# A change to a kernel

A Trainium2 kernel in raw Bass for eight cores. Each change is traced through the code before it is run; then its result is given, and at the end why.

## The inputs

From the reference program:

~~~python
kernel_name = 'mk_recurrent_d1_jaxref_2048_9c1908'
def setup_inputs(seed: int = 0):
    np.random.seed(seed)
    _w = jnp.asarray
    def _L0_attn_setup():
        import jax, jax.numpy as jnp
        import numpy as np
        B, T, FEATS, HEAD = (2, 2048, 2048, 16)
        DIM_HEAD = FEATS // HEAD
        EPS = float(jnp.finfo(jnp.float32).eps)
        def _rms_norm(u, g):
            return u * jax.lax.rsqrt(jnp.mean(u * u, axis=-1, keepdims=True) + EPS) * g
        key = jax.random.key(seed)
        kx, kw = jax.random.split(key)
        x = jax.random.normal(kx, (B, T, FEATS), dtype=jnp.float32)
        W = jax.random.normal(kw, (FEATS, FEATS), dtype=jnp.float32) / np.sqrt(FEATS)
        g1 = jnp.ones((DIM_HEAD,), dtype=jnp.float32)
        g2 = jnp.ones((DIM_HEAD,), dtype=jnp.float32)
        g3 = jnp.ones((DIM_HEAD,), dtype=jnp.float32)
        return {'x': x, 'W': W, 'g1': g1, 'g2': g2, 'g3': g3}
    _L0_attn_in = _L0_attn_setup()
    def _L0_ffn_setup():
        import jax, jax.numpy as jnp
        import numpy as np
        HIDDEN = 2048
        INTER = 8192
        B, S = (4, 1024)
        def _qmatmul(x, w_int8, scale):
            y = jnp.einsum('bsh,ho->bso', x, w_int8.astype(x.dtype))
            return y * scale
        key = jax.random.key(seed)
        ks = jax.random.split(key, 7)
        x = jax.random.normal(ks[0], (B, S, HIDDEN), dtype=jnp.float32)
        w_gate = jax.random.randint(ks[1], (HIDDEN, INTER), -128, 128, dtype=jnp.int32).astype(jnp.int8)
        w_up = jax.random.randint(ks[2], (HIDDEN, INTER), -128, 128, dtype=jnp.int32).astype(jnp.int8)
        w_down = jax.random.randint(ks[3], (INTER, HIDDEN), -128, 128, dtype=jnp.int32).astype(jnp.int8)
        s_gate = jax.random.uniform(ks[4], (INTER,), dtype=jnp.float32) * 0.02 + 0.001
        s_up = jax.random.uniform(ks[5], (INTER,), dtype=jnp.float32) * 0.02 + 0.001
        s_down = jax.random.uniform(ks[6], (HIDDEN,), dtype=jnp.float32) * 0.02 + 0.001
        return {'x': x, 'w_gate': w_gate, 'w_up': w_up, 'w_down': w_down, 's_gate': s_gate, 's_up': s_up, 's_down': s_down}
    _L0_ffn_in = _L0_ffn_setup()
    _d = {
        "L0_attn_x": _L0_attn_in["x"],
        "L0_attn_W": _L0_attn_in["W"],
        "L0_attn_g1": _L0_attn_in["g1"],
        "L0_attn_g2": _L0_attn_in["g2"],
        "L0_attn_g3": _L0_attn_in["g3"],
        "L0_ffn_w_gate": _L0_ffn_in["w_gate"],
        "L0_ffn_w_up": _L0_ffn_in["w_up"],
        "L0_ffn_w_down": _L0_ffn_in["w_down"],
        "L0_ffn_s_gate": _L0_ffn_in["s_gate"],
        "L0_ffn_s_up": _L0_ffn_in["s_up"],
        "L0_ffn_s_down": _L0_ffn_in["s_down"],
    }
    _x0 = _d["L0_attn_x"]
    _d["L0_attn_x"] = jax.random.normal(jax.random.fold_in(jax.random.key(seed), 1), (4, 2048, 2048), dtype=_x0.dtype)
    del _x0
    return _d
~~~

## The kernel

This version passes the check below. Parts that the changes do not touch are left out, as marked.

~~~python
import numpy as np
import ml_dtypes
import concourse.bass as bass
import concourse.mybir as mybir
from concourse.bass_utils import run_bass_kernel_spmd
from contextlib import ExitStack
F32 = mybir.dt.float32
BF16 = mybir.dt.bfloat16
I8 = mybir.dt.int8
AF = mybir.ActivationFunctionType
AX = mybir.AxisListType
ALU = mybir.AluOpType
KB = 1024
NTB = 16
NH = 16
NT = 2048
NC = 2048
# ... lines 18 to 25 stand in the diff
    "cs_done", "cs_copied", "s_all", "rs_set", "sel_set", "f_high", "f_set", "f_turned", "frow_set", "f_spread", "fbc_set", "z_set", "y_done", "y_set",
    "early_gate", "early_up", "early_tanh", "early_gated", "early_fused",
# ... lines 28 to 31 left out
def build():
    nc = bass.Bass("TRN2", target_bir_lowering=False)
    x_in = nc.dram_tensor("x_in", [NT, NC], F32, kind="ExternalInput")
# ... lines 35 to 39 left out
    wgu_in = nc.dram_tensor("wgu_in", [64, 128, 2, 16, 128], I8, kind="ExternalInput")
# ... lines 41 to 48 left out
    def sb(name, shape, dtype, off):
        return nc.alloc_sbuf_tensor_at(name, shape, dtype, offset=base + off)
    xnT_lo = sb("xnT_lo", [128, 16, 1024], BF16, 0)
    rn = sb("rn", [128, 16, 2048], BF16, 32 * KB)
    whT = sb("whT", [128, 16, 2048], BF16, 96 * KB)
    E = sb("E", [128, 24, 1024], BF16, 96 * KB)
    fuse_a = sb("fuse_a", [128, 4, 1024], BF16, 192 * KB)
# ... lines 56 to 61 stand in the diff
    sd_bc = sb("sd_bc", [128, 2048], F32, 0)
    xr_t = [sb(f"xr_t{i}", [128, 512], F32, 8 * KB + i * 2 * KB) for i in range(4)]
    s_sb = [sb(f"s_sb{i}", [128, 512], BF16, 16 * KB + i * KB) for i in range(4)]
    dsc = [sb(f"dsc{i}", [128, 512], F32, 20 * KB + i * 2 * KB) for i in range(2)]
# ... lines 66 to 79 stand in the diff
        (160, 164, 168, 172, 128, 132, 136, 140, 104))]
    w_sq = [sb(f"w_sq{i}", [128, 512], F32, 203 * KB + i * 2 * KB) for i in range(2)]
    s_stage = [sb(f"s_stage{i}", [128, 2048], BF16, 96 * KB + i * 4 * KB) for i in range(2)]
    sml = 200 * KB
    gv = sb("gv", [128, 4], F32, sml + 64)
    ln_part = [sb(f"ln_part{i}", [128, 4, 6], F32, sml + 640 + 128 * i) for i in range(2)]
# ... lines 86 to 88 left out
    S2 = [sb(f"S2_{i}", [128, 16], F32, sml + 320 + 64 * i) for i in range(2)]
# ... lines 90 to 94 left out
    eps = sb("eps", [128, 2], F32, sml + 32)
    rmsS = [sb(f"rmsS{i}", [128, 4], F32, sml + 896 + 32 * i) for i in range(2)]
    rsv = [sb(f"rsv{i}", [128, 8], F32, sml + 960 + 32 * i) for i in range(2)]
    sgv = sb("sgv", [128, 64], F32, sml + 1024)
    suv = sb("suv", [128, 64], F32, sml + 1280)
    ident = sb("ident", [128, 128], BF16, sml + 1536)
# ... lines 101 to 111 stand in the diff
        wd_ld = [ctx.enter_context(nc.semaphore(f"wd_in{i}")) for i in range(8)]
        xr_ld = [ctx.enter_context(nc.semaphore(f"xr_in{i}")) for i in range(4)]
# ... lines 114 to 118 left out
        UNITS = ([(tb, q) for q in range(4) for tb in range(4)]
                 + [(tb, q) for tb in range(4, 14) for q in range(4)]
# ... lines 121 to 132 stand in the diff
        def slot_of(s):
            if s < 16:
# ... lines 135 to 138 left out
        EARLY = 20
        Y_SLOT = (8, 9, 10, 11, 12, 13, 14, 15, 16, 17, 19, 20, 22, 23)
        FILL = (1, 1, 3, 1, 3, 3, 3, 3, 2, 2, 2, 2, 1, 1, 1, 1, 1, 1, 0, 0, 0, 0, 0, 0)
        FILL_0 = (3,) * 16 + (4,) + (2,) * 6 + (0,)
# ... lines 143 to 150 stand in the diff
            if blk < 4:
                return fuse_a[:, blk, :]
            if blk < 6:
# ... lines 154 to 162 stand in the diff
                return rn[:, 2 * min(fc, 7) + half, 1024:2048]
            return ws[fc - 7 if fc else 8][:, 1024 * half:1024 * (half + 1)]
        @block.tensor
        def pe(t):
# ... lines 167 to 187 stand in the diff
                for k in range(16):
                    if tb == 0 and k % 8 == 0:
                        t.wait_ge(wt_ld[2 * q + k // 8], 16)
                    lhsT = (xnT_lo[:, k, 128 * tb:128 * (tb + 1)] if tb < 8
                            else xnT_t[tb % 2][:, k, :])
                    mm = t.matmul(PS[:, pofs:pofs + 512], lhsT,
# ... lines 194 to 201 stand in the diff
                    t.wait_ge(sem["z_set"], 16 * h + row + 1)
                if m == 0:
                    t.wait_ge(sem["fbc_set"], h + 1)
                mm = t.matmul(PS[:, 3072 + 512 * n:3584 + 512 * n],
                              rn[:, h, 128 * row_block(row):128 * (row_block(row) + 1)],
                              E[:, e_slot(h, row), 512 * n:512 * (n + 1)],
# ... lines 208 to 231 stand in the diff
                              start=(k == 0), stop=(k == 15))
                if m == 15:
                    mm.then_inc(sem["early_gate"], 1)
                elif m == 31:
                    mm.then_inc(sem["early_up"], 1)
            def y_row(h, row):
                for n in range(2):
                    y_matmul(h, 2 * row + n)
            def turn_f(h):
                t.wait_ge(sem["f_set"], h + 1)
                t.wait_ge(sem["early_fused"], h + 2)
                t.matmul(PS[0:16, 2560:2688], f_hl[:, :], ident[:, :],
                         start=True, stop=True).then_inc(sem["f_turned"], 1)
            def spread_f(h):
                t.wait_ge(sem["frow_set"], h + 1)
                if h >= 1:
# ... lines 248 to 253 stand in the diff
                mm.then_inc(sem["f_spread"], 1)
            t.wait_ge(sem["consts_set"], 3)
            for h in range(NH):
                t.wait_ge(sem["rnTq_set"], h + 1)
                fill = 0
# ... lines 259 to 266 stand in the diff
                    for n in range(2):
                        mm = t.matmul(
                            PS[:, 1024 * (s % 2) + 512 * n:1024 * (s % 2) + 512 * (n + 1)],
# ... lines 270 to 272 left out
                    mm.then_inc(sem["att_done"], 1)
                    if h >= 1:
# ... lines 275 to 283 left out
                        if s in Y_SLOT:
                            y_row(h - 1, Y_SLOT.index(s))
                    else:
# ... lines 287 to 297 stand in the diff
                            mm.then_inc(sem["cs_done"], 1)
            t.wait_ge(sem["exp_done"], SLOTS * NH)
            y_row(NH - 2, 14)
            y_row(NH - 2, 15)
            for m in range(32):
                if m == 4:
                    turn_f(NH - 1)
                elif m == 12:
                    spread_f(NH - 1)
# ... lines 307 to 317 stand in the diff
                if tb == 1:
                    t.wait_ge(sem["early_fused"], EARLY)
                elif tb >= 2:
                    t.wait_ge(sem["s_staged"], tb - 1)
                for fc in WS_ORDER:
                    if tb == 0:
# ... lines 324 to 326 left out
                        if fc == 15:
                            t.wait_ge(sem["y_set"], NH)
                    lhsT = rn[:, fc, 128 * tb:128 * (tb + 1)]
                    for n in range(4):
                        mm = t.matmul(
                            PS[:, pofs + 512 * n:pofs + 512 * (n + 1)],
# ... lines 333 to 350 stand in the diff
                             start=(k == 0), stop=(k == 15))
                for k in range(16):
                    mm = t.matmul(PS[:, pg + 512:pg + 1024], w[:, 1, k, :],
                                  xnT_lo[:, k, 512 * half:512 * (half + 1)],
                                  start=(k == 0), stop=(k == 15))
                mm.then_inc(sem["gu_done"], 1)
            for oc in range(4):
                for q in range(12):
                    grp = 16 * oc + q
# ... lines 360 to 370 stand in the diff
                        if rt == 7:
                            mm.then_inc(sem["dn_group"], 1)
                for rt in range(8):
                    for q in range(12, 16):
                        grp = 16 * oc + q
# ... lines 376 to 384 stand in the diff
                        if q == 15:
                            mm.then_inc(sem["dn_done"], 1)
                        elif rt == 7:
                            mm.then_inc(sem["dn_group"], 1)
        @block.vector
        def dve(v):
            def gains():
                v.wait_ge(sem["small_in"], 112)
                v.tensor_mul(gv[:, 2:3], gv[:, 0:1], gv[:, 1:2]).then_inc(sem["gq_set"], 1)
                v.wait_ge(sem["gq_set"], 1)
                v.tensor_scalar_mul(gv[:, 2:3], gv[:, 2:3], 0.08838834764831843).then_inc(sem["gq_set"], 1)
# ... lines 396 to 403 left out
                v.tensor_scalar(shift[:, 0:1], shift[:, 0:1], -(128.0 ** 0.5), 64.0,
                                ALU.mult, ALU.add).then_inc(sem["shift_set"], 1)
                v.wait_ge(sem["shift_set"], 1)
                v.tensor_scalar_min(shift[:, 1:2], shift[:, 0:1], 0.0).then_inc(sem["shift_set"], 1)
                v.tensor_scalar_mul(hsg[:, :], sgv[:, 0:16], 0.5).then_inc(sem["gq_set"], 1)
# ... lines 409 to 425 stand in the diff
                             bass.AP(w_sq[i % 2], 0, [[512, 128], [128, 4], [1, 128]]),
                             axis=AX.X).then_inc(sem["w_red"], 1)
            def norm(i):
                tb, q = UNITS[i]
                v.wait_ge(sem["w_rs"], 2 * i + 2)
                v.tensor_tensor(
                    bass.AP(rn, 4 * q * 2048 + tb * 128, [[32768, 128], [2048, 4], [1, 128]]),
                    bass.AP(PS, unit_bank(i), [[4096, 128], [128, 4], [1, 128]]),
                    bass.AP(rsv[i % 2], 0, [[8, 128], [1, 4], [0, 128]]),
# ... lines 435 to 447 stand in the diff
                                    gv[:, 2:3]).then_inc(sem["rnTq_set"], 1)
            def row_sums(h):
                v.wait_ge(sem["exp_done"], SLOTS * (h + 1))
                v.wait_ge(sem["cs_copied"], h + 1)
                v.tensor_add(Sc[:, :], S1[h % 2][:, :], S2[h % 2][:, :]).then_inc(sem["s_all"], 1)
# ... lines 453 to 461 left out
            def rows_of_f(h):
# ... lines 463 to 465 left out
                v.tensor_copy(frow[:, :], PS[0:16, 2560:2688]).then_inc(sem["frow_set"], 1)
            def keep_f(h):
# ... lines 468 to 470 left out
                v.tensor_copy(f_bc[:, :], PS[:, 3072:4096]).then_inc(sem["fbc_set"], 1)
            def scale_row(h, row):
# ... lines 473 to 475 left out
                v.scalar_tensor_tensor(
                    E[:, e_slot(h, row), :], f_bc[:, :], rS[h % 2][:, rb:rb + 1],
                    E[:, e_slot(h, row), :], ALU.add, ALU.mult).then_inc(sem["z_set"], 1)
            def result(h):
# ... lines 480 to 503 stand in the diff
                            ALU.add).then_inc(sem["sel_set"], 1)
            for h in range(NH):
# ... lines 506 to 522 left out
                if h >= 1:
# ... lines 524 to 526 left out
                    for row in range(12, 15):
                        scale_row(h - 1, row)
                else:
# ... lines 530 to 536 stand in the diff
                    early_product(1)
            row_sums(NH - 1)
            result(NH - 2)
            rows_of_f(NH - 1)
# ... lines 541 to 550 stand in the diff
            result(NH - 1)
            for tb in range(8):
                v.wait_ge(sem["s_done"], tb + 1)
                if tb >= 2:
# ... lines 555 to 566 stand in the diff
                    fuse_at(blk)[:, 512 * half:512 * (half + 1)], PS[:, pu:pu + 512],
                    suv[:, blk:blk + 1], silu_t[u % 2][:, :],
                    ALU.mult, ALU.mult).then_inc(sem["fuse_set"], 1)
            v.wait_ge(sem["sd_in"], 16)
            def scale_bank(i):
                oc, rt = divmod(i, 8)
# ... lines 573 to 579 stand in the diff
                v.wait_ge(sem["dn_silu"], i + 1)
                v.wait_ge(sb_ld[i % 4], 16 * (i // 4 + 1))
                v.tensor_tensor(dsc[i % 2][:, :], dsl[i % 2][:, :], s_sb[i % 4][:, :],
                                ALU.mult).then_inc(sem["dn_gated"], 1)
# ... lines 584 to 587 left out
                v.tensor_tensor(outs_t[i % 2][:, :], dsc[i % 2][:, :], xr_t[i % 4][:, :],
                                ALU.add).then_inc(sem["dn_out"], 1)
# ... lines 590 to 596 left out
        def act(s):
# ... lines 598 to 602 left out
            s.dma_start(out=gr2[:, :], in_=bass.AP(g2_in, 0, [[0, 128], [1, 128]])).then_inc(sem["small_in"], 16)
# ... lines 604 to 609 stand in the diff
                s.activation(sc[:, 0:1], mv[:, 1:2], AF.Ln, bias=eps[:, 0:1],
                             scale=1.0).then_inc(sem["ln_rstd"], 1)
                s.wait_ge(sem["ln_rstd"], 3 * tb + 1)
                s.activation(sc[:, 0:1], sc[:, 0:1], AF.Exp, bias=0.0,
                             scale=-0.5).then_inc(sem["ln_rstd"], 1)
                s.wait_ge(sem["ln_rstd"], 3 * tb + 2)
# ... lines 616 to 624 stand in the diff
                if i >= 2:
                    s.wait_ge(sem["rn_set"], i - 1)
                s.activation(rsv[i % 2][:, 0:4], rmsS[i % 2][:, :], AF.Ln, bias=eps[:, 1:2],
                             scale=1.0).then_inc(sem["w_rs"], 1)
                s.wait_ge(sem["w_rs"], 2 * i + 1)
# ... lines 630 to 665 stand in the diff
                for sl in range(SLOTS):
# ... lines 667 to 669 left out
                    if first:
                        dst, total = scores, S2[h % 2][:, rb:rb + 1]
                    else:
                        dst, total = E[:, e_slot(h, (rb + 8) % 16), :], S1[h % 2][:, rb:rb + 1]
                    s.activation(dst, scores, AF.Exp, bias=shift[:, 1:2], scale=1.0,
                                 accum_out=total).then_inc(sem["exp_done"], 1)
                    if h == 0 and sl in (6, 16):
# ... lines 677 to 687 stand in the diff
                s.activation(silu_t[u % 2][:, :], PS[:, pg:pg + 512], AF.Silu,
                             bias=0.0, scale=sgv[:, blk:blk + 1]).then_inc(sem["silu_set"], 1)
            for i in range(32):
# ... lines 691 to 693 left out
                s.activation(dsl[i % 2][:, :], dsc[i % 2][:, :], AF.Silu,
# ... lines 695 to 709 stand in the diff
            turn(0)
            for h in range(1, NH):
# ... lines 712 to 714 left out
            for tb in range(8):
                y.wait_ge(sem["s_staged"], tb + 1)
                y.dma_start(out=s_dram[128 * tb:128 * (tb + 1), :],
# ... lines 718 to 724 stand in the diff
                oc, rt = divmod(i, 8)
# ... lines 726 to 733 left out
            for i in range(32):
                oc, rt = divmod(i, 8)
# ... lines 736 to 743 left out
        def pool(g):
# ... lines 745 to 751 stand in the diff
                    g.wait_ge(wt_ld[i - 3], 16)
                g.dma_start(out=whT[:, 8 * kh:8 * kh + 8, 512 * q:512 * (q + 1)],
                            in_=wt_in[1024 * kh:1024 * (kh + 1),
                                      512 * q:512 * (q + 1)].rearrange(
                                "(k p) c -> p k c", k=8)).then_inc(wt_ld[i], 16)
            def load_wgu(blk):
                if blk >= 2:
                    g.wait_ge(wgu_ld[wgu_place(blk)], 16 * (wgu_loads(blk) - 1))
                g.dma_start(out=wgu[wgu_place(blk)][:, :, :, :],
                            in_=wgu_in[blk, :, :, :, :]).then_inc(wgu_ld[wgu_place(blk)], 16)
            def load_ws(fc):
                for half in range(2):
# ... lines 764 to 781 stand in the diff
            g.wait_ge(sem["y_done"], NH - 1)
# ... lines 783 to 802 stand in the diff
                    if seen % 16 == 0:
                        g.wait_ge(sem["dn_done"], seen // 2)
                    g.wait_ge(wd_ld[grp % 8], 16 * (grp // 8))
                g.dma_start(out=wdb[grp % 8][:, :, :],
                            in_=wd_in[grp, :, :, :]).then_inc(wd_ld[grp % 8], 16)
# ... lines 808 to 847 left out
        in_maps.append(dict(common, x_in=xc))
# ... lines 849 to 855 left out
~~~

## The check

Each version is built for the chip and then run in the instruction-level simulator with its race detector on. The run must end, and the outputs must be finite and agree with the reference within bounds. A version can fail by a data race, a semaphore race, a deadlock, NaN or inf, wrong values, a read of memory that it has not written, or a refusal by the build. The simulator fills memory that was never written with NaN and refuses most reads of bytes that still belong to an earlier tile.

## Change 1, to the kernel above

~~~diff
--- before.py
+++ after.py
@@ -18,8 +18,9 @@
 ITOT = 8192
 SEMAPHORES = (
     "ident_in", "small_in", "consts_set", "gq_set",
-    "x_in0", "x_in1", "x_in2",
-    "ln_part", "ln_mean", "ln_set", "ln_rstd", "xn_set", "xn_turned", "xnT_set",
+    "x_in0", "x_in1", "x_in2", "x_in3", "x_in4", "xT_in0", "xT_in1",
+    "first_in", "first_gate", "first_up", "first_tanh", "first_gated", "first_fused",
+    "ln_part", "ln_mean", "ln_set", "ln_rstd", "xn_set", "xn_turned", "xnT_set", "xnT_copied",
     "w_done", "w_sq", "w_red", "w_rs", "rn_set",
     "shift_max", "shift_set",
     "rnT_in0", "rnT_in1", "rnTq_set", "att_done", "exp_done",
@@ -56,6 +57,9 @@
     fuse_b = sb("fuse_b", [128, 2, 1024], BF16, 203 * KB)
     fuse_c = sb("fuse_c", [128, 2, 1024], BF16, 156 * KB)
     fuse_d = sb("fuse_d", [128, 56, 1024], BF16, 32 * KB)
+    fuse_e = sb("fuse_e", [128, 1024], BF16, 150 * KB)
+    wgu_first = [sb(f"wgu_first{i}", [128, 2, 16, 128], BF16, 80 * KB + i * 8 * KB)
+                 for i in range(2)]
     wgu = [sb(f"wgu{i}", [128, 2, 16, 128], BF16, 160 * KB + i * 8 * KB) for i in range(4)]
     wdb = [sb(f"wdb{i}", [128, 4, 512], BF16, 160 * KB + i * 4 * KB) for i in range(8)]
     silu_t = [sb(f"silu_t{i}", [128, 512], F32, 144 * KB + 2 * KB * i) for i in range(2)]
@@ -66,14 +70,13 @@
     dsl = [sb(f"dsl{i}", [128, 512], F32, 24 * KB + i * 2 * KB) for i in range(2)]
     outs_t = [sb(f"outs_t{i}", [128, 512], F32, 28 * KB + i * 2 * KB) for i in range(2)]
     x_t = [sb(f"x_t{i}", [128, 2048], F32, o)
-           for i, o in enumerate((160 * KB, 168 * KB, 192 * KB))]
+           for i, o in enumerate((160 * KB, 168 * KB, 192 * KB, 32 * KB))]
     xn_t = [sb(f"xn_t{i}", [128, 2048], BF16, 176 * KB + i * 4 * KB) for i in range(2)]
     xnT_t = [sb(f"xnT_t{i}", [128, 16, 128], BF16, 184 * KB + i * 4 * KB) for i in range(2)]
     rnT = [sb(f"rnT{i}", [128, 16, 128], BF16, 160 * KB + i * 4 * KB) for i in range(2)]
     rnTq = [sb(f"rnTq{i}", [128, 16, 128], BF16, 168 * KB + i * 4 * KB) for i in range(2)]
     f_bc = sb("f_bc", [128, 1024], F32, 144 * KB)
     sel = sb("sel", [16, 8, 128], BF16, 148 * KB)
-    frow = sb("frow", [16, 128], BF16, 150 * KB)
     early_e = sb("early_e", [128, 512], F32, 152 * KB)
     early_g = sb("early_g", [128, 512], F32, 154 * KB)
     ws = [sb(f"ws{i}", [128, 2048], BF16, o * KB) for i, o in enumerate(
@@ -101,11 +104,13 @@
     gr1 = sb("gr1", [128, 128], F32, sml + 1792)
     hsg = sb("hsg", [128, 16], F32, sml + 2816)
     hgu = sb("hgu", [128, 16], F32, sml + 2976)
+    frow = sb("frow", [16, 128], BF16, sml + 1792)
     gr2 = sb("gr2", [128, 128], F32, sml + 2304)
     with ExitStack() as ctx:
         PS = ctx.enter_context(nc.psum_tensor("PS", [128, 4096], F32))
         sem = {n: ctx.enter_context(nc.semaphore(n)) for n in SEMAPHORES}
-        x_ld = [sem["x_in0"], sem["x_in1"], sem["x_in2"]]
+        x_ld = [sem["x_in0"], sem["x_in1"], sem["x_in2"], sem["x_in3"]]
+        xT_ld = [sem["xT_in0"], sem["xT_in1"]]
         wt_ld = [ctx.enter_context(nc.semaphore(f"wt_in{i}")) for i in range(8)]
         ws_ld = [ctx.enter_context(nc.semaphore(f"ws_in{i}")) for i in range(16)]
         wgu_ld = [ctx.enter_context(nc.semaphore(f"wgu_in{i}")) for i in range(4)]
@@ -121,12 +126,14 @@
                  + [(14, 0), (14, 1), (15, 0), (15, 1), (14, 2), (14, 3), (15, 2), (15, 3)])
         def unit_bank(i):
             return 512 * ((i + 2) % 6)
-        def turned_behind(i):
-            if 12 <= i < 56:
-                return ((4 + (i - 12) // 4, (i - 12) % 4),)
-            if i in (56, 57):
-                return ((15, 2 * (i - 56)), (15, 2 * (i - 56) + 1))
-            return ()
+        def x_place(tb):
+            return tb if tb < 4 else tb % 2
+        def x_landed(tb):
+            return 16 if tb < 4 else 16 * ((tb - 4) // 2 + 2)
+        def last_unit(tb):
+            return max(i for i, (tile, q) in enumerate(UNITS) if tile == tb)
+        def turn_bank(tb, grp):
+            return (2 + 4 * (tb % 2) + grp) % 8
         SLOTS = 24
         def row_block(row):
             return (row + 8) % 16
@@ -143,8 +150,11 @@
         SUMS = {17: (0,), 18: (1, 2), 19: (3,), 20: (4,), 21: (5, 6), 22: (7,)}
         def unit_in(h):
             return h + 1
+        def U(e):
+            return (1, 3)[e] if e < 2 else e + 2
+        LATE = EARLY + 2
         def wgu_place(blk):
-            return 2 + blk % 2 if blk < 10 else (blk - 8) % 4
+            return 2 + blk % 2 if blk < 11 else blk % 4
         def wgu_loads(blk):
             return sum(wgu_place(b) == wgu_place(blk) for b in range(blk + 1))
         def fuse_at(blk):
@@ -154,9 +164,17 @@
                 return fuse_b[:, blk - 4, :]
             if blk < 8:
                 return fuse_c[:, blk - 6, :]
-            return fuse_d[:, (1, 3, 0, 2)[blk - 8] if blk < 12 else blk - 8, :]
-        def early_bank(u):
-            return 512 * {1: 6, 17: 0, 18: 2}.get(u, 4)
+            if blk == 10:
+                return fuse_e[:, :]
+            return fuse_d[:, {8: 1, 9: 3, 11: 0, 12: 2}.get(blk, blk - 9), :]
+        def early_bank(e):
+            return 512 * {0: 6, 17: 0, 18: 2}.get(e, 4)
+        def sums_at(h):
+            return 2048 if h else 3072
+        def late_bank(u):
+            return 1024 * ((u - LATE) % 4)
+        def down_bank(rt):
+            return 512 * ((rt + 4) % 8)
         WS_ORDER = tuple(range(1, 16)) + (0,)
         def ws_half(fc, half):
             if 1 <= fc < 7 or fc == 15:
@@ -167,21 +185,34 @@
             t.wait_ge(sem["ident_in"], 16)
             def turn_xn(tb, grp):
                 t.wait_ge(sem["xn_set"], tb + 1)
-                if 4 * tb + grp >= 2:
-                    t.wait_ge(sem["xnT_set"], 4 * tb + grp - 1)
-                bank = 6 + grp % 2
+                if tb >= 2:
+                    t.wait_ge(sem["xnT_set"], 4 * (tb - 2) + grp + 1)
+                ofs = 512 * turn_bank(tb, grp)
                 for kk in range(4):
                     k = grp * 4 + kk
                     mm = t.matmul(
-                        PS[:, bank * 512 + kk * 128: bank * 512 + (kk + 1) * 128],
+                        PS[:, ofs + kk * 128:ofs + (kk + 1) * 128],
                         xn_t[tb % 2][:, 128 * k:128 * (k + 1)], ident[:, :],
                         start=True, stop=True)
                 mm.then_inc(sem["xn_turned"], 1)
             for tb in range(4):
                 for grp in range(4):
                     turn_xn(tb, grp)
+            t.wait_ge(sem["xnT_set"], 12)
+            t.wait_ge(sem["xnT_copied"], 4)
+            for b in range(2):
+                t.wait_ge(sem["first_in"], 16 * (b + 1))
+                for up in range(2):
+                    ofs = 512 * ((6 + 2 * b + up) % 8)
+                    for k in range(16):
+                        mm = t.matmul(PS[:, ofs:ofs + 512], wgu_first[b][:, up, k, :],
+                                      xnT_lo[:, k, 0:512], start=(k == 0), stop=(k == 15))
+                    mm.then_inc(sem["first_up" if up else "first_gate"], 1)
             for i, (tb, q) in enumerate(UNITS):
-                t.wait_ge(sem["xnT_set"], 4 * tb + 4)
+                if tb >= 4:
+                    t.wait_ge(xT_ld[tb % 2], 16 * ((tb - 4) // 2 + 1))
+                if i in (4, 5):
+                    t.wait_ge(sem["first_fused"], 2)
                 if i >= 6:
                     t.wait_ge(sem["rn_set"], i - 5)
                 pofs = unit_bank(i)
@@ -194,8 +225,6 @@
                                   whT[:, k, 512 * q:512 * (q + 1)],
                                   start=(k == 0), stop=(k == 15))
                 mm.then_inc(sem["w_done"], 1)
-                for tile, grp in turned_behind(i):
-                    turn_xn(tile, grp)
             def y_matmul(h, m):
                 row, n = divmod(m, 2)
                 if n == 0:
@@ -208,24 +237,26 @@
                               start=(row == 0), stop=(row == 15))
                 if m == 31:
                     mm.then_inc(sem["y_done"], 1)
-            def early_matmul(u, m):
-                blk, half = divmod(u, 2)
+            def early_matmul(e, m):
+                blk, half = divmod(U(e), 2)
                 up, k = divmod(m, 16)
-                pofs = early_bank(u) + 512 * up
+                pofs = early_bank(e) + 512 * up
                 if m == 0:
                     t.wait_ge(wgu_ld[wgu_place(blk)], 16 * wgu_loads(blk))
-                    if u == 0:
+                    if e == 0:
+                        t.wait_ge(sem["first_fused"], 2)
+                    elif e == 1:
                         t.wait_ge(sem["rn_set"], 64)
-                    elif u == 1:
-                        t.wait_ge(sem["xnT_set"], 64)
-                    elif u <= 16:
-                        t.wait_ge(sem["cs_copied"], u - 1)
-                    elif u == 19:
+                    elif e == 2:
+                        t.wait_ge(sem["early_gated"], 2)
+                    elif e <= 16:
+                        t.wait_ge(sem["cs_copied"], e - 1)
+                    elif e == 19:
                         t.wait_ge(sem["cs_copied"], NH)
                 elif m == 16:
-                    if 2 <= u <= 16:
-                        t.wait_ge(sem["frow_set"], u - 1)
-                    elif u == 19:
+                    if 2 <= e <= 16:
+                        t.wait_ge(sem["frow_set"], e - 1)
+                    elif e == 19:
                         t.wait_ge(sem["frow_set"], NH)
                 mm = t.matmul(PS[:, pofs:pofs + 512], wgu[wgu_place(blk)][:, up, k, :],
                               xnT_lo[:, k, 512 * half:512 * (half + 1)],
@@ -248,6 +279,7 @@
                     t.wait_ge(sem["y_set"], h)
                 else:
                     t.wait_ge(sem["sel_set"], 1)
+                    t.wait_ge(sem["cs_copied"], 1)
                 for jb in range(8):
                     mm = t.matmul(PS[:, 3072 + 128 * jb:3072 + 128 * (jb + 1)], sel[:, jb, :],
                                   frow[:, :], start=True, stop=True)
@@ -259,8 +291,6 @@
                 for s in range(SLOTS):
                     if h == 0 and s < 2:
                         t.wait_ge(sem["rn_set"], 60 + 2 * s)
-                    if h == 0 and s == 17:
-                        t.wait_ge(sem["rn_set"], 64)
                     if SLOTS * h + s >= 2:
                         t.wait_ge(sem["exp_done"], SLOTS * h + s - 1)
                     rb, first = slot_of(s)
@@ -287,11 +317,13 @@
                         for m in range(fill, fill + FILL_0[s]):
                             early_matmul(m // 32, m % 32)
                         fill += FILL_0[s]
-                    if s == 17:
-                        t.wait_ge(sem["early_gated"], unit_in(h) + 1 if h >= 1 else 1)
+                    if s == 17 and h >= 1:
+                        t.wait_ge(sem["early_gated"], unit_in(h) + 1)
+                    elif s == 17:
+                        t.wait_ge(sem["early_fused"], 1)
                     for jb in SUMS.get(s, ()):
                         for row in range(8):
-                            mm = t.matmul(PS[:, 2048 + jb:2049 + jb],
+                            mm = t.matmul(PS[:, sums_at(h) + jb:sums_at(h) + jb + 1],
                                           E[:, e_slot(h, row), 128 * jb:128 * (jb + 1)],
                                           ones_c[:, :], start=(row == 0), stop=(row == 7))
                         if jb == 7:
@@ -307,11 +339,11 @@
                 early_matmul(17, m)
             for row in range(2):
                 y_row(NH - 1, row)
-            for u in (18, 19):
+            for e in (18, 19):
                 for m in range(32):
-                    early_matmul(u, m)
+                    early_matmul(e, m)
                     if m % 8 == 7:
-                        y_row(NH - 1, 2 + 4 * (u - 18) + m // 8)
+                        y_row(NH - 1, 2 + 4 * (e - 18) + m // 8)
             t.wait_ge(sem["early_fused"], EARLY - 1)
             for tb in range(8):
                 pofs = (tb % 2) * 2048
@@ -333,18 +365,18 @@
                             lhsT, ws_half(fc, n // 2)[:, 512 * (n % 2):512 * (n % 2 + 1)],
                             start=(fc == 1), stop=(fc == 0))
                 mm.then_inc(sem["s_done"], 1)
-            for u in range(EARLY, 128):
+            for u in range(LATE, 128):
                 blk, half = divmod(u, 2)
-                pg = (u % 4) * 1024
+                pg = late_bank(u)
                 w = wgu[wgu_place(blk)]
                 if half == 0:
                     t.wait_ge(wgu_ld[wgu_place(blk)], 16 * wgu_loads(blk))
-                if u == EARLY:
+                if u == LATE:
                     t.wait_ge(sem["s_staged"], 7)
-                elif u == EARLY + 2:
+                elif u == LATE + 2:
                     t.wait_ge(sem["s_staged"], 8)
-                elif u >= EARLY + 4:
-                    t.wait_ge(sem["fuse_set"], u - EARLY - 3)
+                elif u >= LATE + 4:
+                    t.wait_ge(sem["fuse_set"], u - LATE - 3)
                 for k in range(16):
                     t.matmul(PS[:, pg:pg + 512], w[:, 0, k, :],
                              xnT_lo[:, k, 512 * half:512 * (half + 1)],
@@ -360,11 +392,11 @@
                     t.wait_ge(wd_ld[grp % 8], 16 * (grp // 8 + 1))
                     for rt in range(8):
                         if grp == 0:
-                            t.wait_ge(sem["fuse_set"], 125 - EARLY + rt // 2)
+                            t.wait_ge(sem["fuse_set"], 125 - LATE + rt // 2)
                         elif q == 0:
                             t.wait_ge(sem["dn_scaled"], 8 * (oc - 1) + rt + 1)
                         for u in range(4):
-                            mm = t.matmul(PS[:, 512 * rt:512 * (rt + 1)],
+                            mm = t.matmul(PS[:, down_bank(rt):down_bank(rt) + 512],
                                           fuse_at(4 * q + u)[:, 128 * rt:128 * (rt + 1)],
                                           wdb[grp % 8][:, u, :],
                                           start=(q == 0 and u == 0), stop=False)
@@ -376,9 +408,9 @@
                         if rt == 0:
                             t.wait_ge(wd_ld[grp % 8], 16 * (grp // 8 + 1))
                             if grp == 15:
-                                t.wait_ge(sem["fuse_set"], 128 - EARLY)
+                                t.wait_ge(sem["fuse_set"], 128 - LATE)
                         for u in range(4):
-                            mm = t.matmul(PS[:, 512 * rt:512 * (rt + 1)],
+                            mm = t.matmul(PS[:, down_bank(rt):down_bank(rt) + 512],
                                           fuse_at(4 * q + u)[:, 128 * rt:128 * (rt + 1)],
                                           wdb[grp % 8][:, u, :],
                                           start=False, stop=(q == 15 and u == 3))
@@ -409,17 +441,41 @@
                 v.wait_ge(sem["gq_set"], 3)
                 v.tensor_mul(hgu[:, :], hsg[:, :], suv[:, 0:16]).then_inc(sem["gq_set"], 1)
             def stats(tb):
-                v.wait_ge(x_ld[tb % 3], 16 * (tb // 3 + 1))
-                for c in range(4):
-                    v.bn_stats(ln_part[tb % 2][:, c, :],
-                               x_t[tb % 3][:, 512 * c:512 * (c + 1)]).then_inc(sem["ln_part"], 1)
-                v.wait_ge(sem["ln_part"], 4 * tb + 4)
                 if tb >= 2:
                     v.wait_ge(sem["xn_set"], tb - 1)
+                for c in range(4):
+                    if c == 0:
+                        v.wait_ge(x_ld[x_place(tb)], x_landed(tb))
+                    elif tb == 0 and c == 2:
+                        v.wait_ge(sem["x_in4"], 16)
+                    v.bn_stats(ln_part[tb % 2][:, c, :],
+                               x_t[x_place(tb)][:, 512 * c:512 * (c + 1)]).then_inc(sem["ln_part"], 1)
+                v.wait_ge(sem["ln_part"], 4 * tb + 4)
                 v.bn_aggr(ln_mv[tb % 2][:, :], ln_part[tb % 2][:, :, :]).then_inc(sem["ln_mean"], 1)
                 v.wait_ge(sem["ln_mean"], tb + 1)
                 v.tensor_scalar_mul(ln_mv[tb % 2][:, 0:1], ln_mv[tb % 2][:, 0:1],
                                     -1.0).then_inc(sem["ln_set"], 1)
+            def copy_xnT(tb, grp):
+                ofs = 512 * turn_bank(tb, grp)
+                v.wait_ge(sem["xn_turned"], 4 * tb + grp + 1)
+                v.tensor_copy(xnT_lo[:, 4 * grp:4 * (grp + 1), 128 * tb:128 * (tb + 1)],
+                              PS[:, ofs:ofs + 512]).then_inc(sem["xnT_set"], 1)
+            def first_gate(b):
+                ofs = 512 * ((6 + 2 * b) % 8)
+                v.wait_ge(sem["first_tanh"], b + 1)
+                if b:
+                    v.wait_ge(sem["first_fused"], b)
+                v.scalar_tensor_tensor(
+                    w_sq[1][:, :], w_sq[0][:, :], 1.0, PS[:, ofs:ofs + 512],
+                    ALU.add, ALU.mult).then_inc(sem["first_gated"], 1)
+            def first_product(b):
+                ofs = 512 * ((7 + 2 * b) % 8)
+                v.wait_ge(sem["first_gated"], b + 1)
+                v.wait_ge(sem["first_up"], b + 1)
+                v.scalar_tensor_tensor(
+                    fuse_at(b)[:, 0:512], PS[:, ofs:ofs + 512],
+                    hgu[:, b:b + 1], w_sq[1][:, :],
+                    ALU.mult, ALU.mult).then_inc(sem["first_fused"], 1)
             def sums(i):
                 v.wait_ge(sem["w_sq"], i + 1)
                 v.reduce_sum(rmsS[i % 2][:, :],
@@ -435,13 +491,15 @@
                     ALU.mult).then_inc(sem["rn_set"], 1)
             for tb in range(4):
                 stats(tb)
+            for tb in (0, 1):
+                for grp in range(4):
+                    copy_xnT(tb, grp)
+            for grp in range(4):
+                copy_xnT(3, grp)
             gains()
-            for i in range(64):
-                sums(i)
-                if i >= 1:
-                    norm(i - 1)
-                if i % 4 == 3 and 7 <= i < 55:
-                    stats((i - 7) // 4 + 4)
+            for b in range(2):
+                first_gate(b)
+                first_product(b)
             def turned_and_scaled(h):
                 v.wait_ge(rnT_ld[h % 2], 16 * (h // 2 + 1))
                 v.tensor_scalar_mul(rnTq[h % 2][:, :, :], rnT[h % 2][:, :, :],
@@ -480,24 +538,31 @@
                 v.wait_ge(sem["y_done"], h + 1)
                 v.tensor_scalar_mul(rn[:, h, 0:1024], PS[:, 3072:4096],
                                     gv[:, 3:4]).then_inc(sem["y_set"], 1)
-            def early_gate(u):
-                pofs = early_bank(u)
-                v.wait_ge(sem["early_tanh"], u + 1)
-                if u >= 1:
-                    v.wait_ge(sem["early_fused"], u)
+            def early_gate(e):
+                pofs = early_bank(e)
+                v.wait_ge(sem["early_tanh"], e + 1)
+                if e >= 1:
+                    v.wait_ge(sem["early_fused"], e)
                 v.scalar_tensor_tensor(
                     early_g[:, :], early_e[:, :], 1.0, PS[:, pofs:pofs + 512],
                     ALU.add, ALU.mult).then_inc(sem["early_gated"], 1)
-            def early_product(u):
-                blk, half = divmod(u, 2)
-                pofs = early_bank(u) + 512
-                v.wait_ge(sem["early_gated"], u + 1)
-                v.wait_ge(sem["early_up"], u + 1)
+            def early_product(e):
+                blk, half = divmod(U(e), 2)
+                pofs = early_bank(e) + 512
+                v.wait_ge(sem["early_gated"], e + 1)
+                v.wait_ge(sem["early_up"], e + 1)
                 v.scalar_tensor_tensor(
                     fuse_at(blk)[:, 512 * half:512 * (half + 1)], PS[:, pofs:pofs + 512],
                     hgu[:, blk:blk + 1], early_g[:, :],
                     ALU.mult, ALU.mult).then_inc(sem["early_fused"], 1)
-            turned_and_scaled(0)
+            for i in range(64):
+                sums(i)
+                if i >= 1:
+                    norm(i - 1)
+                if i % 4 == 3 and 7 <= i < 55:
+                    stats((i - 7) // 4 + 4)
+                if i == 62:
+                    turned_and_scaled(0)
             norm(63)
             v.tensor_tensor(sel[:, :, :], bass.AP(ident, 0, [[128, 16], [1, 8], [0, 128]]),
                             bass.AP(ident, 8, [[128, 16], [1, 8], [0, 128]]),
@@ -530,7 +595,7 @@
                     early_product(0)
                     early_gate(1)
                 v.wait_ge(sem["cs_done"], h + 1)
-                v.tensor_copy(S2[h % 2][:, 0:8], PS[:, 2048:2056]).then_inc(sem["cs_copied"], 1)
+                v.tensor_copy(S2[h % 2][:, 0:8], PS[:, sums_at(h):sums_at(h) + 8]).then_inc(sem["cs_copied"], 1)
                 if h >= 1:
                     scale_row(h - 1, 15)
                 else:
@@ -541,10 +606,10 @@
             keep_f(NH - 1)
             for row in range(2):
                 scale_row(NH - 1, row)
-            for u in (17, 18, 19):
-                early_gate(u)
-                early_product(u)
-                for row in range(4 * (u - 17) + 2, 4 * (u - 16) + 2):
+            for e in (17, 18, 19):
+                early_gate(e)
+                early_product(e)
+                for row in range(4 * (e - 17) + 2, 4 * (e - 16) + 2):
                     scale_row(NH - 1, row)
             for row in range(14, 16):
                 scale_row(NH - 1, row)
@@ -555,12 +620,12 @@
                     v.wait_ge(s_st[tb % 2], 16 * (tb // 2))
                 v.tensor_copy(s_stage[tb % 2][:, :],
                               PS[:, (tb % 2) * 2048:(tb % 2) * 2048 + 2048]).then_inc(sem["s_staged"], 1)
-            for u in range(EARLY, 128):
+            for u in range(LATE, 128):
                 blk, half = divmod(u, 2)
-                pu = (u % 4) * 1024 + 512
-                v.wait_ge(sem["gu_done"], u - EARLY + 1)
-                v.wait_ge(sem["silu_set"], u - EARLY + 1)
-                if u == 80:
+                pu = late_bank(u) + 512
+                v.wait_ge(sem["gu_done"], u - LATE + 1)
+                v.wait_ge(sem["silu_set"], u - LATE + 1)
+                if u == 82:
                     v.wait_ge(s_st[0], 64)
                     v.wait_ge(s_st[1], 64)
                 v.scalar_tensor_tensor(
@@ -573,7 +638,7 @@
                 v.wait_ge(sem["dn_done"], i + 1)
                 if i >= 2:
                     v.wait_ge(sem["dn_out"], i - 1)
-                v.tensor_tensor(dsc[i % 2][:, :], PS[:, 512 * rt:512 * (rt + 1)],
+                v.tensor_tensor(dsc[i % 2][:, :], PS[:, down_bank(rt):down_bank(rt) + 512],
                                 sd_bc[:, 512 * oc:512 * (oc + 1)],
                                 ALU.mult).then_inc(sem["dn_scaled"], 1)
             def gate_and_add(i):
@@ -604,6 +669,7 @@
             s.dma_start(out=sgv[:, :], in_=sg_in.ap()).then_inc(sem["small_in"], 16)
             s.dma_start(out=suv[:, :], in_=su_in.ap()).then_inc(sem["small_in"], 16)
             s.wait_ge(sem["consts_set"], 3)
+            s.activation(rsv[0][:, 4:5], eps[:, 0:1], AF.Ln, bias=0.0, scale=1.0)
             def normalize(tb):
                 mv, sc = ln_mv[tb % 2], ln_sb[tb % 2]
                 s.wait_ge(sem["ln_set"], tb + 1)
@@ -616,9 +682,11 @@
                 s.activation(sc[:, 1:2], mv[:, 0:1], AF.Identity, bias=0.0,
                              scale=sc[:, 0:1]).then_inc(sem["ln_rstd"], 1)
                 s.wait_ge(sem["ln_rstd"], 3 * tb + 3)
-                if tb >= 2:
+                if 2 <= tb < 6:
                     s.wait_ge(sem["xn_turned"], 4 * (tb - 1))
-                s.activation(xn_t[tb % 2][:, :], x_t[tb % 3][:, :], AF.Identity,
+                elif tb >= 6:
+                    s.wait_ge(xT_ld[tb % 2], 16 * ((tb - 6) // 2 + 1))
+                s.activation(xn_t[tb % 2][:, :], x_t[x_place(tb)][:, :], AF.Identity,
                              bias=sc[:, 1:2], scale=sc[:, 0:1]).then_inc(sem["xn_set"], 1)
             def root(i):
                 s.wait_ge(sem["w_red"], i + 1)
@@ -630,36 +698,42 @@
                 s.activation(rsv[i % 2][:, 0:4], rsv[i % 2][:, 0:4], AF.Exp, bias=0.0,
                              scale=-0.5).then_inc(sem["w_rs"], 1)
             def copy_xnT(tb, grp):
-                bank = 6 + grp % 2
+                ofs = 512 * turn_bank(tb, grp)
                 s.wait_ge(sem["xn_turned"], 4 * tb + grp + 1)
-                dst = (xnT_lo[:, 4 * grp:4 * (grp + 1), 128 * tb:128 * (tb + 1)] if tb < 8
-                       else xnT_t[tb % 2][:, 4 * grp:4 * (grp + 1), :])
-                s.copy(dst, PS[:, bank * 512:(bank + 1) * 512]).then_inc(sem["xnT_set"], 1)
+                s.copy(xnT_lo[:, 4 * grp:4 * (grp + 1), 128 * tb:128 * (tb + 1)],
+                       PS[:, ofs:ofs + 512]).then_inc(sem["xnT_copied"], 1)
             for tb in range(4):
                 normalize(tb)
-                for grp in range(4):
-                    copy_xnT(tb, grp)
+            for grp in range(4):
+                copy_xnT(2, grp)
+            s.wait_ge(sem["gq_set"], 4)
+            for b in range(2):
+                ofs = 512 * ((6 + 2 * b) % 8)
+                s.wait_ge(sem["first_gate"], b + 1)
+                if b:
+                    s.wait_ge(sem["first_gated"], b)
+                s.activation(w_sq[0][:, :], PS[:, ofs:ofs + 512], AF.Tanh, bias=0.0,
+                             scale=hsg[:, b:b + 1]).then_inc(sem["first_tanh"], 1)
             for i in range(64):
                 pofs = unit_bank(i)
                 s.wait_ge(sem["w_done"], i + 1)
                 if i >= 2:
                     s.wait_ge(sem["w_red"], i - 1)
+                else:
+                    s.wait_ge(sem["first_fused"], 2)
                 s.activation(w_sq[i % 2][:, :], PS[:, pofs:pofs + 512], AF.Square,
                              bias=0.0, scale=128.0 ** -0.5).then_inc(sem["w_sq"], 1)
-                for tile, grp in turned_behind(i):
-                    copy_xnT(tile, grp)
                 if i >= 1:
                     root(i - 1)
                 if i % 4 == 1 and 9 <= i < 57:
                     normalize((i - 9) // 4 + 4)
             root(63)
             s.wait_ge(sem["shift_set"], 2)
-            s.wait_ge(sem["gq_set"], 4)
-            def early_tanh(u):
-                blk, pofs = u // 2, early_bank(u)
-                s.wait_ge(sem["early_gate"], u + 1)
-                if u >= 1:
-                    s.wait_ge(sem["early_gated"], u)
+            def early_tanh(e):
+                blk, pofs = U(e) // 2, early_bank(e)
+                s.wait_ge(sem["early_gate"], e + 1)
+                if e >= 1:
+                    s.wait_ge(sem["early_gated"], e)
                 s.activation(early_e[:, :], PS[:, pofs:pofs + 512], AF.Tanh, bias=0.0,
                              scale=hsg[:, blk:blk + 1]).then_inc(sem["early_tanh"], 1)
             for h in range(NH):
@@ -677,11 +751,11 @@
                         early_tanh(sl // 10)
                     elif h >= 1 and sl == 7:
                         early_tanh(unit_in(h))
-            for u in range(17, EARLY):
-                early_tanh(u)
-            for u in range(EARLY, 128):
-                blk, i = u // 2, u - EARLY
-                pg = (u % 4) * 1024
+            for e in range(17, EARLY):
+                early_tanh(e)
+            for u in range(LATE, 128):
+                blk, i = u // 2, u - LATE
+                pg = late_bank(u)
                 s.wait_ge(sem["gu_done"], i + 1)
                 if i >= 2:
                     s.wait_ge(sem["fuse_set"], i - 1)
@@ -695,15 +769,29 @@
                              bias=0.0, scale=1.0).then_inc(sem["dn_silu"], 1)
         @block.sync
         def sp_queue(y):
-            for tb in range(NTB):
-                if tb >= 3:
-                    y.wait_ge(sem["xn_set"], tb - 2)
-                if 4 <= tb < 7:
-                    y.wait_ge(wt_ld[(4, 6, 7)[tb - 4]], 16)
-                y.dma_start(out=x_t[tb % 3][:, :],
-                            in_=x_in[128 * tb:128 * (tb + 1), :]).then_inc(x_ld[tb % 3], 16)
+            def load_x(tb):
+                y.dma_start(out=x_t[x_place(tb)][:, :],
+                            in_=x_in[128 * tb:128 * (tb + 1), :]).then_inc(x_ld[x_place(tb)], 16)
+            y.dma_start(out=x_t[0][:, 0:1024], in_=x_in[0:128, 0:1024]).then_inc(x_ld[0], 16)
+            y.dma_start(out=x_t[0][:, 1024:2048],
+                        in_=x_in[0:128, 1024:2048]).then_inc(sem["x_in4"], 16)
+            for tb in range(1, 4):
+                load_x(tb)
+            y.wait_ge(sem["xn_set"], 2)
+            for tb in (4, 5):
+                y.wait_ge(wt_ld[(4, 6)[tb - 4]], 16)
+                load_x(tb)
+            for tb in range(4, NTB):
+                y.wait_ge(sem["xn_set"], tb + 1)
+                if tb >= 10:
+                    y.wait_ge(sem["w_done"], last_unit(tb - 2) + 1)
+                y.dma_start_transpose(
+                    out=(xnT_lo[:, :, 128 * tb:128 * (tb + 1)] if tb < 8
+                         else xnT_t[tb % 2][:, :, :]),
+                    in_=xn_t[tb % 2][:, :]).then_inc(xT_ld[tb % 2], 16)
+                if tb + 2 < NTB:
+                    load_x(tb + 2)
             y.wait_ge(sem["rn_set"], 59)
-            y.wait_ge(sem["xn_set"], NTB)
             def turn(h):
                 y.dma_start_transpose(
                     out=rnT[h % 2][:, :, :], in_=rn[:, h, :]).then_inc(rnT_ld[h % 2], 16)
@@ -718,7 +806,7 @@
                             in_=s_stage[tb % 2][:, :]).then_inc(s_st[tb % 2], 16)
             y.wait_ge(s_st[0], 64)
             y.wait_ge(s_st[1], 64)
-            y.wait_ge(sem["gu_done"], 128 - EARLY)
+            y.wait_ge(sem["gu_done"], 128 - LATE)
             y.dma_start(out=sd_bc[:, :],
                         in_=bass.AP(sd_in, 0, [[0, 128], [1, 2048]])).then_inc(sem["sd_in"], 16)
             def load_x_and_s(i):
@@ -745,7 +833,10 @@
             g.memset(eps[:, 0:1], 1e-5).then_inc(sem["consts_set"], 1)
             g.memset(eps[:, 1:2], 1.1920928955078125e-07).then_inc(sem["consts_set"], 1)
             g.memset(ones_c[:, :], 1.0).then_inc(sem["consts_set"], 1)
-            g.wait_ge(x_ld[1], 16)
+            g.wait_ge(x_ld[2], 16)
+            for b in range(2):
+                g.dma_start(out=wgu_first[b][:, :, :, :],
+                            in_=wgu_in[b, :, :, :, :]).then_inc(sem["first_in"], 16)
             for i in range(8):
                 q, kh = divmod(i, 2)
                 if i >= 3:
@@ -764,18 +855,20 @@
                     g.dma_start(out=ws_half(fc, half),
                                 in_=ws_in[128 * fc:128 * (fc + 1),
                                           1024 * half:1024 * (half + 1)]).then_inc(ws_ld[fc], 16)
-            g.wait_ge(sem["xn_turned"], 64)
+            g.wait_ge(xT_ld[1], 96)
             load_wgu(0)
             g.wait_ge(sem["att_done"], 1)
             load_wgu(1)
+            g.wait_ge(sem["early_up"], 1)
+            load_wgu(2)
             for i in range(7):
                 g.wait_ge(sem["early_up"], 2 * i + 2)
-                load_wgu(i + 2)
+                load_wgu(i + 3)
                 g.wait_ge(sem["y_set"], 2 * i + 2)
                 if i >= 1:
                     load_ws(i)
             g.wait_ge(sem["early_up"], 16)
-            load_wgu(9)
+            load_wgu(10)
             g.wait_ge(sem["att_done"], SLOTS * NH)
             for fc in range(7, 11):
                 load_ws(fc)
@@ -783,20 +876,18 @@
             for fc in range(11, 15):
                 load_ws(fc)
             g.wait_ge(sem["early_up"], 18)
-            load_wgu(10)
-            g.wait_ge(sem["early_up"], EARLY)
             load_wgu(11)
             g.wait_ge(sem["y_done"], NH)
             load_ws(15)
             load_ws(0)
             g.wait_ge(sem["s_done"], 8)
             for blk in range(12, 64):
-                if blk >= 14:
-                    g.wait_ge(sem["gu_done"], 2 * (blk - 13))
+                if blk >= 15:
+                    g.wait_ge(sem["gu_done"], 2 * (blk - 14))
                 load_wgu(blk)
             for grp in range(64):
                 if grp < 8:
-                    g.wait_ge(sem["gu_done"], 2 * (51 + grp // 2))
+                    g.wait_ge(sem["gu_done"], 2 * (50 + grp // 2))
                 else:
                     seen = grp - 7
                     g.wait_ge(sem["dn_group"], seen - seen // 16)
~~~

### Trace

1. The hunks, in order.
 - Semaphores: adds `x_in3`, `x_in4`, `xT_in0/1`, `first_*`, `xnT_copied`.
 - SBUF: `fuse_e` at 150 KB, `wgu_first` at 80 and 88 KB, `x_t[3]` at 32 KB, `frow` moved to `sml + 1792`.
 - Helpers: `x_place`, `turn_bank`, `U`, `LATE`, `wgu_place`, `fuse_at`, `sums_at`, `late_bank`, `down_bank`.
 - PE: tiles 0 to 3 are turned over eight banks, two `first` units are added, tiles 4 to 15 wait on `xT_ld`, and early and late units are renumbered.
 - DVE: split load in `stats`, `copy_xnT`, first gate and product, and `turned_and_scaled(0)` moved to i = 62.
 - ACT: an added Ln, copies of tile 2, two Tanh, and `normalize` waiting on `xT_ld`.
 - SP: split first load and DMA transposes of `xn_t`.
 - Pool: loads of `wgu_first`, and shifted `load_wgu` waits.

2. Unit coverage. The `first` units are 0 and 2. `U(0)=1`, `U(1)=3`, `U(2)=4`, `U(19)=21`, and `LATE=22`. Units 0 to 127 occur once each. The first units use tokens 0 to 511 of `xnT_lo`, from tiles 0 to 3, which matches half 0.

3. Fused storage. Blocks 8, 9, 11 and 12 take slots 1, 3, 0 and 2; block 13 takes 4 and block 63 takes 54. They are distinct and end at 142 KB. Block 10 takes 150–152 KB, between `sel` (148–150) and `early_e` (152). `s_stage` starts at 96 KB, which is slot 32, block 41, unit 82; `if u == 82` agrees. Does `frow` destroy a live `gr1`? It overlaps the first 256 bytes of `gr1`, whose visible role belongs to the gains, before any head. Part of `gains` is left out, so the read itself is not shown.

4. Turning banks. Tile 0 uses 2–5, tile 1 uses 6,7,0,1, tile 2 uses 2–5 and tile 3 uses 6,7,0,1. For tile 2, group 0, PE waits `xnT_set` 1; for tile 3, group 3, it waits 8. DVE copies tiles 0, 1, 3 in that order, giving 12, and ACT copies tile 2, giving `xnT_copied` 4. First unit 0 uses banks 6,7 and first unit 1 uses 0,1, after `xnT_set` 12. Units i = 0..3 use banks 2..5. Units 4 and 5 use banks 0 and 1 and wait `first_fused` 2. No bank is shared unordered.

5. New early storage. `x_t[2]` and `fuse_a` share 192–200 KB. `first_product` follows `first_tanh`, which ACT issues after all four `normalize` calls, and `x_place` never returns 2 again. `x_t[3]` lies under `rn[:,0..1]`; `norm(0)` waits `w_rs` 2, also issued on ACT after `normalize(3)`. `wgu_first` lies under `rn[:,12..15]`, first written by q = 3 units, i = 12 on, while PE finished the first units before unit 0. These close.

6. First weight loads. Pool runs:
`for b in range(2): g.dma_start(out=wgu_first[b]..., ...).then_inc(sem["first_in"], 16)`.
PE runs `t.wait_ge(sem["first_in"], 16 * (b + 1))`. Can 16 be reached without load 0 having landed? Between the two `dma_start` lines Pool has no wait, so both are in flight on one semaphore. The Trainium skill (DMA: Bandwidth & Descriptors) says each of the 16 engines posts its own +1 as its share lands, and that two DMAs in flight sharing one semaphore can fill each other's count. Eight engines finished with both loads give 16 while eight shares of load 0 are missing. PE's b = 0 wait then passes and reads `wgu_first[0]` early. The b = 1 wait for 32 is sound; the b = 0 wait is not.

7. Does another line order load 0 before PE's first read? The preceding PE waits are `xnT_set` 12 and `xnT_copied` 4, and neither depends on `first_in`. Other streams with partial waits are guarded: `load_wgu` waits `16 * (wgu_loads(blk) - 1)` before reusing its semaphore, `wd_ld` waits `16 * (grp // 8)`, and each `wt_ld` is its own semaphore. `small_in` is shared, but its wait is for the printed total, 112. The finding stands.

8. x loads. Place 0 receives tile 0 (16), tile 4 (32) and tile 6 (48); `x_landed` gives the same. Tile 0's second half is on its own `x_in4`, waited at c = 2. Tile 4 is loaded after `xn_set` 2, and tile 6 after `xn_set` 5. These semaphores never carry two open loads.

9. Transposes. `normalize(6)` waits `xT_ld[0]` 16, so tile 6's transpose starts after tile 4's has landed; `normalize(15)` waits `xT_ld[1]` 80. Each semaphore is serial. `xnT_t` is rewritten for tile 10 after `w_done` of tile 8's last unit. Tile 15 waits `w_done` 56, while PE unit 56 needs only tile 14. No cycle appears. Both streams issue from SP, so the skill's two-stream hazard does not arise. The element layout has the same form as `rnT`.

10. Pool's `g.wait_ge(xT_ld[1], 96)` precedes `load_wgu(0)` into 176–184 KB, over both `xn_t` buffers. Tile 14's transpose reads `xn_t[0]` and completes on `xT_ld[0]`, which Pool does not wait on. Does the wait imply it? `normalize(15)` implies only tile 13, and `normalize(14)` only tile 12. The same page denies general completion order within a queue, but says an engine's semaphore write lands after its earlier writes, so two transposes spread over the same 16 engines may be covered on the chip. This is a second, weaker suspicion of a data race, and it comes much later.

11. Heads. For h = 0 the sums use bank 6 after `early_fused` 1, and `spread_f(0)` now waits `cs_copied` 1. `turned_and_scaled(0)` at i = 62 follows `norm(61)`; SP needs only `rn_set` 59, so no deadlock.

12. Tail. Unit 22 uses banks 0,1 after `s_staged` 7, and unit 24 uses 4,5 after 8. Unit 124 sits on banks 4,5 and is fused at `fuse_set` 103, equal to `125 - LATE`; `down_bank(0)` is bank 4. Block 15 replaces block 11 after `gu_done` 2, and `wdb[0]` replaces block 60 after `gu_done` 100. Block 11 replaces block 9 after `early_up` 18. All hold.

13. Weighing. The shared `first_in` with a wait for a partial count is present on every schedule and is met before the first projection unit. The `xn_t[0]` overwrite is later and less certain. The forecast is a semaphore race on `first_in`.

Verdict before the run: it fails with a semaphore race (chance of passing: 10 in 100).

### Result

The version failed with a semaphore race.

~~~text
SemaphoreRace: PE (I-236) waits for semaphore $111 first_in >= 16, which can be met by Pool (I-15609) (incremented it to 16) and also by Pool (I-15610) (incremented it to 32): on hardware the wait may pass after either.
~~~

## Trying a fix

Step 6 found it: PE (I-236) waits for 16 on `first_in`, which Pool's unordered loads I-15609 and I-15610 both raise. Each load needs its own semaphore; this keeps both in flight. Step 10's separate, weaker suspicion, tile 14's transpose from `xn_t[0]`, if it holds, needs `xT_ld[0]` 96 before `load_wgu(0)`.

~~~diff
--- before.py
+++ after.py
@@ -20,5 +20,5 @@
     "ident_in", "small_in", "consts_set", "gq_set",
     "x_in0", "x_in1", "x_in2", "x_in3", "x_in4", "xT_in0", "xT_in1",
-    "first_in", "first_gate", "first_up", "first_tanh", "first_gated", "first_fused",
+    "first_in0", "first_in1", "first_gate", "first_up", "first_tanh", "first_gated", "first_fused",
     "ln_part", "ln_mean", "ln_set", "ln_rstd", "xn_set", "xn_turned", "xnT_set", "xnT_copied",
     "w_done", "w_sq", "w_red", "w_rs", "rn_set",
@@ -202,5 +202,5 @@
             t.wait_ge(sem["xnT_copied"], 4)
             for b in range(2):
-                t.wait_ge(sem["first_in"], 16 * (b + 1))
+                t.wait_ge(sem[f"first_in{b}"], 16)
                 for up in range(2):
                     ofs = 512 * ((6 + 2 * b + up) % 8)
@@ -837,5 +837,5 @@
             for b in range(2):
                 g.dma_start(out=wgu_first[b][:, :, :, :],
-                            in_=wgu_in[b, :, :, :, :]).then_inc(sem["first_in"], 16)
+                            in_=wgu_in[b, :, :, :, :]).then_inc(sem[f"first_in{b}"], 16)
             for i in range(8):
                 q, kh = divmod(i, 2)
@@ -856,4 +856,5 @@
                                 in_=ws_in[128 * fc:128 * (fc + 1),
                                           1024 * half:1024 * (half + 1)]).then_inc(ws_ld[fc], 16)
+            g.wait_ge(xT_ld[0], 96)
             g.wait_ge(xT_ld[1], 96)
             load_wgu(0)
~~~

Each `first_in` semaphore now receives one load's 16, so neither wait can be met by the other load. Six transposes raise each `xT_ld` to exactly 96, and SP issues them without needing `load_wgu(0)`, so the added wait can be met. The patch uses one more semaphore, and part of the list is left out; that total is likely safe. A second race hidden by the first remains the larger risk, in the moved buffers or shifted unit waits. Chance of passing: 80 in 100.

The patched version passed the check.

The run confirms the separate semaphores and the count of semaphores, which the forecast took partly from left-out lines; the patched version was not run on a chip. The patch cures the fault and keeps both loads in flight. The added wait on `xT_ld[0]` may be more order than needed: "needs `xT_ld[0]` 96" is unproven. It gives up only some freedom to start `load_wgu(0)` before tile 14's transpose has landed.

## Why change 1 failed

The deciding rule is the one that step 6 takes from the Trainium skill (DMA: Bandwidth & Descriptors). A wait for less than the total of all loads in flight on one semaphore does not name the load that met it. Before the change blocks 0 and 1 were loaded through `load_wgu`, each on its own `wgu_ld` semaphore, and PE waited on that one. By the skill page a chip could be harmed too: the gate matmuls of block 0 could read weights that have not all landed. No chip run shows it.

The trace in hindsight. The forecast was right. Step 6 decided it, with the eight-and-eight count, and step 7 confirmed that no other PE wait covers load 0. Step 3 leaves the last read of `gr1` to left-out lines of `gains`. Step 7's remark on `small_in` rests on a wait for 112, seven increments of 16, of which only three are printed. The doubt in step 10, `load_wgu(0)` over `xn_t[0]`, is closed in the patched version by the wait for 96 on `xT_ld[0]`. The failing run's message names only `first_in` and does not show whether it was a fault.

To carry over. When a change issues several DMAs in a loop on one semaphore with no wait between them, test each consumer's threshold: any wait below the total of all loads in flight can be filled by the wrong load. Give each load its own semaphore, wait for the full count, or order the later load after the consumer's wait or after the increments that this wait counts.
